# Moving the evacuation of the normalised-input transposes from VectorE to ScalarE in the preparation phase, and delaying the first interleaved max pieces

A Trainium2 kernel in raw Bass, reviewed for correctness before it was run.

## The reference

~~~python
import numpy as np
import jax
import jax.numpy as jnp
def _softmax(x, axis=-1):
    return jax.nn.softmax(x, axis=axis)
def _gelu(x):
    return jax.nn.gelu(x, approximate=True)
def _silu(x):
    return jax.nn.silu(x)
def _sigmoid(x):
    return jax.nn.sigmoid(x)
def _layernorm(x, axis=-1, eps=1e-05):
    m = jnp.mean(x, axis=axis, keepdims=True)
    v = jnp.var(x, axis=axis, keepdims=True)
    return (x - m) / jnp.sqrt(v + eps)
def _scatter_add(tgt, idx, src, axis=0):
    return tgt.at[idx].add(src)
def _segment_sum(src, seg, n):
    return jax.ops.segment_sum(src, seg, n)
kernel_name = 'mk_flamingo_gated_d1_seqx_r4_ca9f71'
def setup_inputs(seed: int=0):
    np.random.seed(seed)
    _w = jnp.asarray
    def _rec_inputs():
        import jax
        import jax.numpy as jnp
        _rk = jax.random.key(seed)
        x = -0.0002928 + 1 * jax.random.normal(jax.random.fold_in(_rk, 1), (4, 512, 256), jnp.float32)
        _lenS = 512 - jax.random.randint(jax.random.fold_in(_rk, 7), (4,), 0, max(1, 512 // 4) + 1, jnp.int32)
        _lenS2 = 1601 - jax.random.randint(jax.random.fold_in(_rk, 8), (4,), 0, max(1, 1601 // 4) + 1, jnp.int32)
        _ctx_512P = jax.random.normal(jax.random.fold_in(_rk, 11), (4, 16, 128), jnp.float32)
        _ctx_512c = jax.random.dirichlet(jax.random.fold_in(_rk, 511), 0.3 * jnp.ones((16,), jnp.float32), (4, 1601))
        _ctx_512t = jnp.einsum('bsk,bkd->bsd', _ctx_512c, _ctx_512P)
        _ctx_512t = _ctx_512t * jax.lax.rsqrt(jnp.mean(jnp.square(_ctx_512t)) + 1e-12) * 0.953939
        ctx_512 = 0.00222621 + 0.99962 * (_ctx_512t + 0.3 * jax.random.normal(jax.random.fold_in(_rk, 611), (4, 1601, 128), jnp.float32))
        _g = jax.random.normal(jax.random.fold_in(_rk, 9001), (2, 1), jnp.float32)
        _g = jnp.sign(_g) * jnp.maximum(jnp.abs(_g), 1.0) + (_g == 0) * 1.0
        g_xattn = _g[0]
        g_ffn = _g[1]
        return (x, ctx_512, g_xattn, g_ffn)
    x, ctx_512, g_xattn, g_ffn = _rec_inputs()
    def _L0_xattn_setup():
        import jax, jax.numpy as jnp
        import numpy as np
        B, T, TC, C, CC, H = (2, 512, 128, 256, 128, 16)
        D = C // H
        def _heads(t):
            b, l, _ = t.shape
            return t.reshape(b, l, H, D).transpose(0, 2, 1, 3)
        key = jax.random.key(seed)
        ks = jax.random.split(key, 18)
        w = lambda k, i, o: jax.random.normal(k, (i, o), jnp.float32) / np.sqrt(i).astype(np.float32)
        return {'x': jax.random.normal(ks[0], (B, T, C), jnp.float32), 'cross_input': jax.random.normal(ks[1], (B, TC, CC), jnp.float32), 'Wk': w(ks[2], C, C), 'bk': jnp.zeros((C,), jnp.float32), 'Wq': w(ks[3], C, C), 'bq': jnp.zeros((C,), jnp.float32), 'Wv': w(ks[4], C, C), 'bv': jnp.zeros((C,), jnp.float32), 'Wck': w(ks[5], CC, C), 'bck': jnp.zeros((C,), jnp.float32), 'Wcq': w(ks[6], C, C), 'bcq': jnp.zeros((C,), jnp.float32), 'Wcv': w(ks[7], CC, C), 'bcv': jnp.zeros((C,), jnp.float32), 'Wp': w(ks[8], C, C), 'bp': jnp.zeros((C,), jnp.float32)}
    _L0_xattn_all = _L0_xattn_setup()
    _L0_xattn_in = {k: v for k, v in _L0_xattn_all.items() if k in ('Wk', 'bk', 'Wq', 'bq', 'Wv', 'bv', 'Wck', 'bck', 'Wcq', 'bcq', 'Wcv', 'bcv', 'Wp', 'bp')}
    del _L0_xattn_all
    def _L0_ffn_setup():
        import jax, jax.numpy as jnp
        import numpy as np
        H, I, E_ROUTED, TOP_K = (256, 704, 7, 2)
        B, S = (4, 512)
        def _expert(h, g, u, d):
            return jnp.einsum('...i,hi->...h', jax.nn.silu(h @ g.T) * (h @ u.T), d)
        key = jax.random.key(seed)
        ks = jax.random.split(key, 10)
        sc = 0.02
        return {'x': jax.random.normal(ks[0], (B, S, H), dtype=jnp.float32), 'sg': jax.random.normal(ks[1], (I, H), dtype=jnp.float32) * sc, 'su': jax.random.normal(ks[2], (I, H), dtype=jnp.float32) * sc, 'sd': jax.random.normal(ks[3], (H, I), dtype=jnp.float32) * sc, 'rg': jax.random.normal(ks[4], (E_ROUTED, I, H), dtype=jnp.float32) * sc, 'ru': jax.random.normal(ks[5], (E_ROUTED, I, H), dtype=jnp.float32) * sc, 'rd': jax.random.normal(ks[6], (E_ROUTED, H, I), dtype=jnp.float32) * sc, 'wr': jax.random.normal(ks[7], (E_ROUTED, H), dtype=jnp.float32) * sc, 'rb': jnp.zeros((E_ROUTED,), dtype=jnp.float32)}
    _L0_ffn_all = _L0_ffn_setup()
    _L0_ffn_in = {k: v for k, v in _L0_ffn_all.items() if k in ('sg', 'su', 'sd', 'rg', 'ru', 'rd', 'wr', 'rb')}
    del _L0_ffn_all
    return {'x': x, 'ctx_512': ctx_512, 'g_xattn': g_xattn, 'g_ffn': g_ffn, 'L0_xattn_Wk': _L0_xattn_in['Wk'], 'L0_xattn_bk': _L0_xattn_in['bk'], 'L0_xattn_Wq': _L0_xattn_in['Wq'], 'L0_xattn_bq': _L0_xattn_in['bq'], 'L0_xattn_Wv': _L0_xattn_in['Wv'], 'L0_xattn_bv': _L0_xattn_in['bv'], 'L0_xattn_Wck': _L0_xattn_in['Wck'], 'L0_xattn_bck': _L0_xattn_in['bck'], 'L0_xattn_Wcq': _L0_xattn_in['Wcq'], 'L0_xattn_bcq': _L0_xattn_in['bcq'], 'L0_xattn_Wcv': _L0_xattn_in['Wcv'], 'L0_xattn_bcv': _L0_xattn_in['bcv'], 'L0_xattn_Wp': _L0_xattn_in['Wp'], 'L0_xattn_bp': _L0_xattn_in['bp'], 'L0_ffn_sg': _L0_ffn_in['sg'], 'L0_ffn_su': _L0_ffn_in['su'], 'L0_ffn_sd': _L0_ffn_in['sd'], 'L0_ffn_rg': _L0_ffn_in['rg'], 'L0_ffn_ru': _L0_ffn_in['ru'], 'L0_ffn_rd': _L0_ffn_in['rd'], 'L0_ffn_wr': _L0_ffn_in['wr'], 'L0_ffn_rb': _L0_ffn_in['rb']}
def reference(x, ctx_512, g_xattn, g_ffn, L0_xattn_Wk, L0_xattn_bk, L0_xattn_Wq, L0_xattn_bq, L0_xattn_Wv, L0_xattn_bv, L0_xattn_Wck, L0_xattn_bck, L0_xattn_Wcq, L0_xattn_bcq, L0_xattn_Wcv, L0_xattn_bcv, L0_xattn_Wp, L0_xattn_bp, L0_ffn_sg, L0_ffn_su, L0_ffn_sd, L0_ffn_rg, L0_ffn_ru, L0_ffn_rd, L0_ffn_wr, L0_ffn_rb):
    import jax
    import jax.numpy as jnp
    def _L0_xattn_ref(x, cross_input, Wk, bk, Wq, bq, Wv, bv, Wck, bck, Wcq, bcq, Wcv, bcv, Wp, bp):
        import jax, jax.numpy as jnp
        import numpy as np
        B, T, TC, C, CC, H = (2, 512, 128, 256, 128, 16)
        D = C // H
        def _heads(t):
            b, l, _ = t.shape
            return t.reshape(b, l, H, D).transpose(0, 2, 1, 3)
        scale = np.float32(1.0 / np.sqrt(D))
        q = _heads(x @ Wq + bq)
        k = _heads(x @ Wk + bk)
        v = _heads(x @ Wv + bv)
        att = jnp.einsum('bhqd,bhkd->bhqk', q, k) * scale
        causal = jnp.tril(jnp.ones((T, T), bool))
        att = jnp.where(causal[None, None], att, -jnp.inf)
        y = jnp.einsum('bhqk,bhkd->bhqd', jax.nn.softmax(att, axis=-1), v)
        qc = _heads(x @ Wcq + bcq)
        kc = _heads(cross_input @ Wck + bck)
        vc = _heads(cross_input @ Wcv + bcv)
        attc = jnp.einsum('bhqd,bhkd->bhqk', qc, kc) * scale
        y = y + jnp.einsum('bhqk,bhkd->bhqd', jax.nn.softmax(attc, axis=-1), vc)
        y = y.transpose(0, 2, 1, 3).reshape(x.shape[0], T, C)
        return y @ Wp + bp
    def _L0_ffn_ref(x, sg, su, sd, rg, ru, rd, wr, rb):
        import jax, jax.numpy as jnp
        import numpy as np
        H, I, E_ROUTED, TOP_K = (256, 704, 7, 2)
        B, S = (4, 512)
        def _expert(h, g, u, d):
            return jnp.einsum('...i,hi->...h', jax.nn.silu(h @ g.T) * (h @ u.T), d)
        shared_out = _expert(x, sg, su, sd)
        logits = x @ wr.T + rb
        probs = jax.nn.softmax(logits, axis=-1)
        scores, idx = jax.lax.top_k(probs, TOP_K)
        scores = scores / scores.sum(axis=-1, keepdims=True)
        w = jnp.sum(scores[..., None] * jax.nn.one_hot(idx, E_ROUTED, dtype=x.dtype), axis=-2)
        out = shared_out
        for e in range(E_ROUTED):
            out = out + w[..., e:e + 1] * _expert(x, rg[e], ru[e], rd[e])
        return out
    x = x + jnp.tanh(g_xattn[0]) * _L0_xattn_ref(_layernorm(x, axis=-1), ctx_512, L0_xattn_Wk, L0_xattn_bk, L0_xattn_Wq, L0_xattn_bq, L0_xattn_Wv, L0_xattn_bv, L0_xattn_Wck, L0_xattn_bck, L0_xattn_Wcq, L0_xattn_bcq, L0_xattn_Wcv, L0_xattn_bcv, L0_xattn_Wp, L0_xattn_bp)
    x = x + jnp.tanh(g_ffn[0]) * _L0_ffn_ref(_layernorm(x, axis=-1), L0_ffn_sg, L0_ffn_su, L0_ffn_sd, L0_ffn_rg, L0_ffn_ru, L0_ffn_rd, L0_ffn_wr, L0_ffn_rb)
    return x
_drawn_inputs = setup_inputs
def setup_inputs(seed=0):
    import zlib
    import numpy as np
    out = dict(_drawn_inputs(seed))
    spreads = {'L0_xattn_bk': (0.0, 2.0),
     'L0_xattn_bq': (0.0, 0.757),
     'L0_xattn_bv': (0.0, 0.1),
     'L0_xattn_bck': (0.0, 2.0),
     'L0_xattn_bcq': (0.0, 0.513),
     'L0_xattn_bcv': (0.0, 0.1),
     'L0_xattn_bp': (0.0, 0.1),
     'L0_ffn_rb': (0.0, 0.8)}
    factors = {'L0_ffn_rg': 3.334,
     'L0_ffn_ru': 3.29,
     'L0_ffn_rd': 3.293,
     'L0_ffn_wr': 4.006,
     'L0_ffn_sg': 2.79}
    for name, (base, spread) in spreads.items():
        noise = np.random.default_rng([zlib.crc32(name.encode()), seed]).standard_normal(out[name].shape)
        drawn = base * np.exp(spread * noise) if base else spread * noise
        out[name] = jnp.asarray(drawn.astype(out[name].dtype))
    for name, factor in factors.items():
        out[name] = (out[name] * factor).astype(out[name].dtype)
    return out
~~~

## The kernel before

This version passed the check below.

Parts that the change does not touch are left out, as marked.

~~~python
from contextlib import ExitStack
import numpy as np
import concourse.bass as bass
from concourse import mybir
F32 = mybir.dt.float32
BF16 = mybir.dt.bfloat16
U32 = mybir.dt.uint32
ACT = mybir.ActivationFunctionType
ALU = mybir.AluOpType
AX_X = mybir.AxisListType.X
P = 128
B, T, C = 4, 512, 256
TC, CC = 1601, 128
H, D = 16, 16
NB = 4
NS = NB + 2
NU = B * H
TT = T // P
NT = B * TT
CT = -(-TC // P)
CTAIL = TC - (CT - 1) * P
VT = TT + CT
NE, I = 7, 704
TOP = 2
E8 = NE + 1
CUTS = [(i, min(P, I - i)) for i in range(0, I, P)]
IT = len(CUTS)
WHOLE, REST = divmod(I, P)
SHARED_CUTS = [(i, min(P, I - i)) for i in range(0, I, P)]
assert len(SHARED_CUTS) == IT == WHOLE + 1 and 2 * REST == P
WE = 4 * I + IT * C
NTOK = B * T
NSLOT = (NTOK * TOP + NE * (P - 1)) // P
SHARED = NE
ROUTE_WIDTHS = [P, P, P, NT, E8 * E8, NSLOT, NSLOT + 1, NT, 1]
ROUTE_COLS = sum(ROUTE_WIDTHS)
ROUTE_AT = [(sum(ROUTE_WIDTHS[:i]), sum(ROUTE_WIDTHS[:i + 1])) for i in range(len(ROUTE_WIDTHS))]
SCALE = float(D) ** -0.5
EPS = 1e-5
LOW = -1e30
KROWS = 6 * D
MROWS = 2
VW = 32
CHUNK = 512
NCH = TC // CHUNK
TAIL = TC - NCH * CHUNK
CROSS_PIECES = [("cross", qt, j) for qt in range(TT) for j in range(NCH)]
MAX_PIECES = (CROSS_PIECES[0:1] + [("tail",), ("left", 1)] + CROSS_PIECES[1:4] + [("diag",)] + CROSS_PIECES[4:11]
              + [("left", 3)] + CROSS_PIECES[11:])
NMAX = len(MAX_PIECES)
NDVE = NMAX - 1
DIAG = MAX_PIECES.index(("diag",))
LEFT = {1: [(1, 0), (2, P)], 3: [(3, 0)]}
X, Y = True, False
GROUPS = [[(X, 0, 0), (X, 1, 512)], [(X, 2, 0), (Y, 0, 512)], [(X, 3, 0), (X, 4, 512)], [(X, 5, 0), (Y, 1, 512)],
          [(X, 6, 0), (X, 7, 512)], [(X, 8, 0), (X, 12, 512)], [(X, 9, 0), (X, 10, 512)],
          [(X, 11, 0), (Y, 2, 512), (Y, 3, 768)]]
BUFFER = [0, 1, 2, 3, 4, 5, 2, 3]
BUF_AT = [2048, 3072, 0, 1024, 4096, 5120]
BUF_END = 6144
NG = len(GROUPS)
PHASES = [[(X, 0), (X, 1), (X, 2), (Y, 0)], [(X, 3), (X, 4), (X, 5), (Y, 1)],
          [(X, 6), (X, 7), (X, 8), (X, 12)], [(X, 9), (X, 10), (X, 11), (Y, 2), (Y, 3)]]
NPH = len(PHASES)
EXPS_BY = [2, 4, 6, NG]
MASKS_BY = [1, 2, 2, TT]
MASKED = [(0, 1), (1, 3), (2, 7), (3, 7)]
WHERE = {(c, kt): BUF_AT[BUFFER[g]] + c0 for g, grp in enumerate(GROUPS) for c, kt, c0 in grp}
NR = 4
VR = 2
NQ = 5
CROSS, SELF, REST_SUMS = (0, 1, 2), 3, 4
CPAD = CT * P
KSIZE, QSIZE = (T + CPAD) // 2, T
BACK = 2
DONE = NMAX - BACK
MAXED = NMAX + DONE
NREDUCED = NU * NDVE - (MAXED - 2)
LN_SUMS_AT, LN_STD_AT, LN_ROWS_AT = [15, 20, 20, 20], [10, 15, 15, 15], [8, 11, 11, 11]
def numbered(order):
    out, maxes, scores = [], 0, 0
    for word in order.split():
# ... lines 83 to 90 left out
        else:
            out.append((word,))
    assert maxes == NMAX and scores == NG
    return out
PE_ORDER = numbered("max score max score max values3 "
                    "max score max score rows max max max values0 "
                    "max max score max score max max values1 "
                    "spare max score max score max rest values2")
FIRST_SCORES = [item for item in PE_ORDER if item[0] == "score" and item[1] < 2]
FIRST_ORDER = FIRST_SCORES + [item for item in PE_ORDER if item not in FIRST_SCORES]
ENTRIES = [item for item in PE_ORDER if item[0] in ("max", "spare", "rest")]
RING = 3
assert len(ENTRIES) % RING == 0
XN_BANK = [0, 1, 4, 5, 6, 7, 4, 5]
GH = P // D
NGRP = NU // GH
BEGUN = GH - 2
TURNS = NGRP - 1
DENS_IN, RECIP_IN, SUMS_IN, OUT_IN, RECIP_AT = 3, 4, 6, 7, 6
assert GH % NR == 0 and BEGUN >= 2
def group_of(u):
    done = u - BEGUN
    return divmod(done, GH) if 0 <= done < GH * TURNS else (None, None)
def run_steps(step):
    for u in range(NU):
        step(u, u % NR, u > 0, u + 1 < NU, u + 2 < NU, *group_of(u))
FIRST_AHEAD = 16
AHEAD = 10
WARM = 28
TURN_AHEAD = 4
PREP_CHUNKS = [(0, 401), (401, 801), (801, 1201), (1201, 1601)]
def width(cross, kt):
    return T if cross else T - kt * P
def program(nc, a):
    ctx = ExitStack()
    with ctx:
        def sb(name, shape, dt=F32):
            return ctx.enter_context(nc.sbuf_tensor(name, shape, dt))
        def sem(name):
            return ctx.enter_context(nc.semaphore(name))
        q_parts = nc.dram_tensor("q_parts", (NU, D, 3, 2 * T), BF16, kind="Internal").ap()
        k_parts = nc.dram_tensor("k_parts", (NU, D, 3, T + TC), BF16, kind="Internal").ap()
        o_parts = nc.dram_tensor("o_parts", (NU, NQ * VW, T), F32, kind="Internal").ap()
        recip_rows = nc.dram_tensor("recip_rows", (NGRP, 2, GH, T), F32, kind="Internal").ap()
        xn_rows = nc.dram_tensor("xn_rows", (NTOK, C), F32, kind="Internal").ap()
        ps = ctx.enter_context(nc.psum_tensor("ps", [P, 7, 512], F32))
        ps7 = ctx.enter_context(nc.psum_tensor("ps7", [P, 512], F32))
        x = sb("x", [P, NT, C])
        xnT = sb("xnT", [P, B, 2, T])
        yT = xnT[:, :, :, :].rearrange("p b k t -> p (b k) t")
        shared = sb("shared", [P, NT * C])
        xn = shared[:, :].rearrange("p (t c) -> p t c", t=NT)
        parts = [("values", NU * VT * D), ("big", B * TC), ("kst", (NR - 1) * KSIZE), ("qst", (NR - 1) * QSIZE),
                 ("vst", VR * VT * VW), ("wq", 6 * C), ("wck", C), ("wv", 2 * C), ("wcv", C), ("res", NB * 512)]
        place, end = {}, 0
        for part, n in parts:
            place[part] = (end, end + n)
            end += n
        arena = sb("arena", [P, max(end, (NE + 1) * WE)])
        def region(part):
            return arena[:, place[part][0]:place[part][1]]
# ... lines 152 to 194 left out
        DW = T // D
# ... lines 196 to 242 left out
        PARTS = 5
# ... lines 244 to 250 left out
        reached = lanes[:, E8 * NT:E8 * NT + NSLOT * (NE - 1)].rearrange("p (i e) -> p i e", i=NSLOT)
        LEAD = NT // 2
        running = lanes[:, 4 * P:4 * P + 2 * (LEAD + NT) * E8].rearrange("p (b t e) -> p b t e", b=2, t=LEAD + NT)
        table_read = lanes[:, 7 * P - 64:7 * P - 64 + PARTS * NSLOT].rearrange("p (w i) -> p w i", w=PARTS)
        table, empty, result_at = [lanes[:, 4 * P + i * NSLOT:4 * P + (i + 1) * NSLOT] for i in range(3)]
        weights = arena[:, 0:(NE + 1) * WE].rearrange("p (e w) -> p e w", e=NE + 1)
        wgus = weights[:, SHARED, 0:4 * I].rearrange("p (k i) -> p k i", k=2)
        wds = weights[:, SHARED, 4 * I:WE].rearrange("p (i c) -> p i c", i=IT)
        LENT = 3
        hT = [h.rearrange("p (i t) -> p i t", i=IT) for h in (
            arena[:, LENT * WE:LENT * WE + IT * T], shared[:, 0:IT * T], work[:, :], shared[:, 0:IT * T])]
        HT_TILES = IT * T // C
        xg = wp
        yt = bv
        QUARTER, PIECE = P // 4, C // 4
        back = bv[:, 2, 0:NSLOT]
        row_at = bv[:, 2, NSLOT:2 * NSLOT].bitcast(U32)
        xgT = work[:, 0:4 * P].rearrange("p (b k t) -> p b k t", b=2, k=2)
        hidT = work[:, 4 * P:4 * P + 2 * WHOLE * P].rearrange("p (b i t) -> p b i t", b=2, i=WHOLE)
        hid_rest = work[:, WHOLE * T:WHOLE * T + 2 * P].rearrange("p (b t) -> p b t", b=2)
        gu_of = weights[:, :, 0:4 * I].rearrange("p e (j k i) -> p e j k i", j=2, k=2)
        HALF = WHOLE - 1
        gu = weights[:, SHARED, 0:4 * HALF * P].rearrange("p (j k i) -> p j k i", j=2, k=2)
        gu_last = weights[:, SHARED, 4 * HALF * P:4 * I].rearrange("p (k i) -> p k i", k=2)
        names = ("loaded first_load bias_load early late masks_load x_first seq1 seq2 seq3 setup_done ln_done std_ready sqrt_done prep_mm prep_freed hi_done mid_done "
                 "split_done scr0 scr1 scr2 scr3 scr4 scr5 stack0 stack1 stack2 stack3 v_ready qk_done exp_done pv_done max_mm max_red diag_in diag_masked diag_max mx_clear mcols_clear "
                 "m_all m_hi m_split rows_tr rows_evac rows_ready masked o_evac o_even o_odd rest_evac rest_even rest_odd parts_free den_in num_in den_half den_sum den_third num_half num_third num_sum recip_done recip_out recip_in y_cross y_self y_done dve_chain "
                 "pool_chain proj_mm xn_turned xn_freed x2_ready tanh_done bias_gated x_biased wr_ready logits_mm logits_out logits_turned gap_ready exp2_done "
                 "first_rows rows_out took_ready counts_mm counts_out lane_ready table_mm table_out "
                 "shared_load routed_load route_load up_mm silu_done h_done rest_zeros down_mm acc_done gathered0 gathered1 xT_ready "
                 "copied up2_mm silu2_done h2_done down2_mm y_ready scattered based routed rows_ready2").split()
        S = {n: sem(n) for n in names}
        scr = [S[f"scr{i}"] for i in range(NS)]
        stack = [S[f"stack{i}"] for i in range(NR)]
        sequence = [S["x_first"], S["seq1"], S["seq2"], S["seq3"]]
        gathered = [S["gathered0"], S["gathered1"]]
        o_written = [S["o_even"], S["o_odd"]]
        rest_written = [S["rest_even"], S["rest_odd"]]
        block = ctx.enter_context(nc.Block())
        def bank_of(*item):
            return (ps[:, 4, :], ps[:, 5, :], ps7[:, :])[ENTRIES.index(item) % RING]
        rows_bank = ps[:, 6, 0:P]
        NPROJ = 6
        def proj_bank(t):
            if t >= 2 * NPROJ:
                return (ps[:, 4, 0:C], ps[:, 5, 0:C], ps[:, 6, 0:C], ps7[:, 0:C])[t % TT]
            return (ps[:, 4, 0:C], ps[:, 5, 0:C], ps7[:, 0:C], ps[:, 2, 0:C], ps[:, 3, 0:C], ps[:, 6, 0:C])[t % NPROJ]
        def xn_bank(n):
            return ps7[:, :] if XN_BANK[n] == 7 else ps[:, XN_BANK[n], :]
# ... lines 300 to 328 left out
        for b in range(1, B):
            later_loads.append((*sequences(b, b + 1), sequence[b]))
            for c0, c1 in ((b * TC, b * TC + TC // 2), (b * TC + TC // 2, (b + 1) * TC)):
                later_loads.append((ctxT[:, c0:c1], a["ctxT"][:, c0:c1], sequence[b]))
            if b == 1:
                later_loads += [(*load, S["masks_load"]) for load in mask_loads]
            if b == B - 2:
                later_loads += [(*load, S["late"]) for load in late_loads]
        FIRST_LOADS, BIASES, EARLY, LOADED, MASKS, LATE = [16 * len(l) for l in (
            first_loads, bias_loads, early_loads, weight_loads, mask_loads, late_loads)]
        def mixed(some, others):
            return [p for _, p in sorted([((i + 0.5) / len(l), p) for l in (some, others) for i, p in enumerate(l)])]
        contexts = [mixed([("split", b, 3, hf, c0, c1) for hf in range(2) for c0, c1 in PREP_CHUNKS],
                          [("value", b, t) for t in range(TT, VT)]) for b in range(B)]
        own = [mixed([("split", b, t, hf, 0, T) for t in range(3) for hf in range(2)],
                     [("value", b, t) for t in range(TT)]) for b in range(B)]
        turns = [[("turn", b, k) for k in range(2)] for b in range(B)]
        sections = [contexts[0][:FIRST_AHEAD] + turns[0] + contexts[0][FIRST_AHEAD:FIRST_AHEAD + TURN_AHEAD]]
        for b in range(B):
            rest = contexts[b][FIRST_AHEAD + TURN_AHEAD if b == 0 else AHEAD:] + (contexts[b + 1][:AHEAD] if b < B - 1 else [])
            section = mixed(rest, own[b])
            if b < B - 1:
                section = section[:-TURN_AHEAD] + turns[b + 1] + section[-TURN_AHEAD:]
            sections.append(section)
        pieces = sections[0] + sections[1] + sections[2] + mixed(
            sections[3] + sections[4], [("max", c // NMAX, c % NMAX) for c in range(MAXED)])
        split_of = {}
        for n, p in enumerate(pieces):
            if p[0] == "split":
                split_of[n] = len(split_of)
        NSPLIT = len(split_of)
        NPREP = 7
        def prep_bank(n):
            return ps[:, (n - len(pieces)) % NPREP, :]
        def prep_clear(eng, bank):
            eng.wait_ge(S["prep_freed"], len(pieces) - NPREP + bank + 1)
        SWITCH = min(s for n, s in split_of.items() if n >= len(sections[0]) + len(sections[1]))
        LOAD_AFTER = [*range(5), *range(6, 6 + 2 * (len(later_loads) - 8), 2)]
        LOAD_AFTER += [max(SWITCH, LOAD_AFTER[-1]) + 6 + 2 * i for i in range(3)]
        def cut_slot(s):
            if s % NS < NB:
                return cut[:, s % NS, :, :]
            at = (0 if s >= SWITCH else B - 1) * TC + (s % NS - NB) * (3 * T // 2)
            return ctxT[:, at:at + 3 * T // 2].bitcast(BF16).rearrange("p (i t) -> p i t", i=3)
        def res_slot(s):
            if s % NS < NB:
                return res[:, s % NS, :]
            b = 0 if s >= SWITCH else B - 1
            return xnT[:, b, s % NS - NB, :]
        def uses(k, before):
            return len(range(k, before, NS))
        FIRST = 1 + max(s for n, s in split_of.items() if pieces[n][1] == 0)
        begin = [min(n for n, p in enumerate(pieces) if p[0] != "max" and p[1] == b) for b in range(B)]
        turn_end = {b: 1 + max(n for n, p in enumerate(pieces) if p[:2] == ("turn", b)) for b in range(B)}
        turn_at = [turn_end[b] - 2 for b in range(B)]
        ROWS_AT = pieces.index(("max", 0, NMAX - 1)) + 8
        REST_OF_FIRST = min(n for n, p in enumerate(pieces) if p[0] == "split" and p[4] >= first_cols
                            or p[0] == "value" and p[2] >= TT and (p[2] - TT + 1) * P > first_cols)
        SETUP = turn_end[1]
        BIAS_AT = []
# ... lines 389 to 399 left out
        def _(sp):
            for dst, src in first_loads:
                sp.dma_start(dst, src).then_inc(S["first_load"], 16)
            for dst, src in bias_loads:
                sp.dma_start(dst, src).then_inc(S["bias_load"], 16)
            for dst, src in early_loads:
                sp.dma_start(dst, src).then_inc(S["early"], 16)
            dst, src = sequences(0, 1)
            sp.dma_start(dst, src).then_inc(S["x_first"], 16)
            for dst, src in weight_loads:
                sp.dma_start(dst, src).then_inc(S["loaded"], 16)
            RUNS = ((0, 48), (48, 80), (80, 96))
            def stack_load(u, r, run, q):
# ... lines 413 to 426 left out
            for n, p in enumerate(pieces):
# ... lines 428 to 432 left out
                if i == 0:
                    for k in range(NS):
                        sp.wait_ge(scr[k], 16 * uses(k, FIRST))
                    sp.wait_ge(S["pool_chain"], 3 * NR)
                    sp.wait_ge(S["setup_done"], 1)
                if 0 <= i < len(first_stacks):
                    stack_load(*first_stacks[i])
                sp.wait_ge(S["split_done"], s + 1)
                sp.dma_start(scratch(b, t, hf, c0, c1), cut_slot(s)[:, :, 0:c1 - c0]).then_inc(scr[s % NS], 16)
                if s == LOAD_AFTER[-3]:
                    for k in range(NB, NS):
                        sp.wait_ge(scr[k], 16 * uses(k, SWITCH))
                if s in LOAD_AFTER:
                    dst, src, landed = later_loads[LOAD_AFTER.index(s)]
# ... lines 447 to 520 left out
            for b in range(B):
                sp.wait_ge(S["ln_done"], NT + TT * (b + 1))
                sp.dma_start(xn_rows[b * T:(b + 1) * T].rearrange("(t p) c -> p t c", p=P),
                             xn[:, b * TT:(b + 1) * TT, :]).then_inc(S["first_rows" if b < B - 1 else "rows_out"], 16)
# ... lines 525 to 547 left out
        def _(pe):
# ... lines 549 to 589 left out
            def max_piece(u, r, c):
                bank_free(u, "max", c)
                v, piece, slot = (u + 1, c + DONE, r + 1) if c < BACK else (u + 2, c - BACK, r + 2)
                max_product(v, slot % NR, piece, bank_of("max", c)).then_inc(S["max_mm"], 1)
            def max_rows(v, out):
                pe.wait_ge(S["m_split"], v + 1)
# ... lines 596 to 598 left out
            for _ in range(WARM):
                pe.matmul(ps7[:, 0:P], mcols[:, :], mcols[:, :], start=True, stop=True)
            pe.wait_ge(S["first_load"], FIRST_LOADS)
            for n, p in enumerate(pieces):
                bk = prep_bank(n)
                if n >= NPREP:
                    pe.wait_ge(S["prep_freed"], n - NPREP + 1)
                b = p[1]
                if n == REST_OF_FIRST:
                    pe.wait_ge(S["early"], EARLY)
                if n == ROWS_AT:
                    max_rows(0, ps7[:, 0:P])
                if b > 0 and n == begin[b]:
                    pe.wait_ge(sequence[b], 48)
                if p[0] == "max":
                    _, v, c = p
                    if v == 0 and c == 0:
                        pe.wait_ge(S["pool_chain"], 3 * NR)
                        pe.wait_ge(S["setup_done"], 1)
                    if c == 0:
                        pe.wait_ge(stack[v], 96)
                    mm = max_product(v, v, c, bk)
                elif p[0] == "turn":
                    if p[2] == 0:
                        pe.wait_ge(S["loaded"], LOADED)
                        pe.wait_ge(S["ln_done"], TT * (b + 1))
                    mm = layer_turn(bk, b, p[2])
                elif p[0] == "split":
                    _, _, t, hf, c0, c1 = p
                    if t < 3:
                        pe.wait_ge(S["prep_freed"], turn_end[b])
                        for k in range(2):
                            mm = pe.matmul(bk, wq[:, t, k, hf * P:(hf + 1) * P], xnT[:, b, k, :],
# ... lines 632 to 635 left out
                else:
# ... lines 637 to 641 left out
                    else:
                        k0 = (t - TT) * P
                        kn = min(P, TC - k0)
                        mm = pe.matmul(bk[0:kn, 0:C], ctxT[:, b * TC + k0:b * TC + k0 + kn], wcv[:, :],
                                       start=True, stop=True)
                mm.then_inc(S["prep_mm"], 1)
            def score(u, r, g, i):
                cross, kt, c0 = GROUPS[g][i]
# ... lines 650 to 730 left out
            def turn_logits():
# ... lines 732 to 734 left out
                mm.then_inc(S["logits_turned"], 1)
            pe.wait_ge(S["late"], LATE)
            pe.wait_ge(S["max_red"], NREDUCED)
            pe.wait_ge(S["rows_evac"], NU)
# ... lines 739 to 751 left out
            def turn_xn(b):
                pe.wait_ge(S["ln_done"], NT + TT * (b + 1))
                if b > 0:
                    pe.wait_ge(S["x2_ready"], NT)
# ... lines 756 to 828 left out
            def expert_of(i):
                return pe.value_load(tile_expert[0:1, bass.ds(i, 1)], min_val=0, max_val=NE - 1)
            def turn(i, b):
                up_main(i, b, 0)
                e = expert_of(i - 1)
# ... lines 834 to 889 left out
        def _(act):
            def deviations(k, b0, b1):
                act.wait_ge(S["std_ready"], k)
                act.activation(sd[:, b0 * TT:b1 * TT], sd[:, b0 * TT:b1 * TT], ACT.Sqrt).then_inc(S["sqrt_done"], 1)
            def first_part(n):
                _, b, t, hf, c0, c1 = pieces[n]
                s = split_of[n]
                act.wait_ge(S["prep_mm"], n + 1)
                if s >= NS:
                    act.wait_ge(scr[s % NS], 16 * (s // NS))
                act.activation(cut_slot(s)[:, place_of(t)[0], 0:c1 - c0], prep_bank(n)[:, 0:c1 - c0], ACT.Identity,
                               bias=bqk[:, t, hf:hf + 1]).then_inc(S["hi_done"], 1)
            def second_part(n):
                _, b, t, hf, c0, c1 = pieces[n]
                s = split_of[n]
                act.wait_ge(S["prep_freed"], n + 1)
                act.activation(cut_slot(s)[:, place_of(t)[1], 0:c1 - c0], res_slot(s)[:, 0:c1 - c0], ACT.Copy
                               ).then_inc(S["mid_done"], 1)
            def rows_out(v, out):
                act.wait_ge(S["rows_tr"], v + 1)
                if v:
                    act.wait_ge(S["rows_ready"], v * 16)
                act.activation(rowst[:, :], out[0:MROWS * 2 * TT, 0:P], ACT.Copy).then_inc(S["rows_evac"], 1)
            def rows_load(v, r):
                act.wait_ge(S["rows_evac"], v + 1)
                act.dma_start(qst[r][KROWS:KROWS + MROWS, :, :].rearrange("p i t -> p (i t)"), rowst[:, :]
                              ).then_inc(S["rows_ready"], 16)
            act.wait_ge(S["mcols_clear"], 1)
            act.activation(warm[:, :], mcols[:, 0:1], ACT.Sqrt)
            act.wait_ge(S["bias_load"], BIASES)
            splits = sorted(split_of)
            first_part(splits[0])
            for n, n_next in zip(splits, splits[1:]):
                first_part(n_next)
                second_part(n)
                if n < ROWS_AT <= n_next:
                    rows_out(0, ps7)
                    rows_load(0, 0)
                for b in range(B):
                    if n < turn_at[b] - LN_STD_AT[b] <= n_next:
                        deviations(1 + b, b, b + 1)
                        if b == B - 1:
                            act.activation(warm[:, :], gates[:, 0:1], ACT.Exp)
                if n < SETUP + 7 <= n_next:
                    act.wait_ge(S["masks_load"], MASKS)
                    act.activation(tg[:, :], gates[:, :], ACT.Tanh).then_inc(S["tanh_done"], 1)
            second_part(splits[-1])
            def diag_out(u):
                act.wait_ge(S["max_mm"], u * NMAX + (BACK + DIAG + 1))
                act.wait_ge(S["diag_max"], u + 2)
                act.activation(router[:, 0:T], bank_of("max", BACK + DIAG), ACT.Copy).then_inc(S["diag_in"], 1)
            def rest_out(u):
                act.wait_ge(S["pv_done"], u * NPH + 3)
                if u >= 2:
                    act.wait_ge(rest_written[u % 2], 16 * (u // 2))
                act.activation(restsb[u % 2][P - VW:P, :], bank_of("rest")[P - VW:P, :], ACT.Copy).then_inc(S["rest_evac"], 1)
            def sums_out(u):
                v = u - 1
                act.wait_ge(S["pv_done"], u * NPH)
                if v >= 2:
                    act.wait_ge(o_written[v % 2], 16 * (v // 2))
                act.activation(osb[v % 2], ps[:, 6, :], ACT.Copy).then_inc(S["o_evac"], 1)
            def step(u, r, prev, nxt, nxt2, group=None, h=None):
                for g in range(NG):
# ... lines 954 to 985 left out
            def xn_out(b):
                for n in (2 * b, 2 * b + 1):
                    act.wait_ge(S["xn_turned"], n + 1)
                    act.activation(xnT[:, b, n % 2, :], xn_bank(n), ACT.Copy).then_inc(S["xn_freed"], 1)
            def shared_silu(tb, it0=0, it1=IT):
                for it, (i0, m) in [*enumerate(SHARED_CUTS)][it0:it1]:
# ... lines 992 to 1015 left out
            act.wait_ge(S["logits_mm"], 1)
            act.activation(logit_rows, ps7[:, :], ACT.Copy).then_inc(S["logits_out"], 1)
            shared_silu(1, 2, IT)
            act.wait_ge(S["gap_ready"], 1)
# ... lines 1020 to 1025 left out
            act.wait_ge(S["table_mm"], 8)
            act.activation(table_read.rearrange("p w i -> p (w i)"), ps7[:, 0:PARTS * NSLOT], ACT.Copy).then_inc(S["table_out"], 1)
            def expert_of(i):
                return act.value_load(tile_expert[0:1, bass.ds(i, 1)], min_val=0, max_val=NE - 1)
            def copy_main(e, j):
                act.activation(gu[:, j:j + 1, :, :], gu_of[:, bass.ds(e, 1), j, :, 0:HALF * P], ACT.Copy).then_inc(S["copied"], 1)
            def copy_last(e):
                w = HALF * P
                act.activation(gu_last[:, :, 0:P + REST].unsqueeze(1), gu_of[:, bass.ds(e, 1), 0, :, w:I], ACT.Copy)
                act.activation(gu_last[:, :, P + REST:2 * P].unsqueeze(1), gu_of[:, bass.ds(e, 1), 1, :, w + P:I], ACT.Copy)
                act.activation(gu_last[:, :, 2 * P:3 * P].unsqueeze(1), gu_of[:, bass.ds(e, 1), 1, :, w:w + P], ACT.Copy
                               ).then_inc(S["copied"], 1)
            def turn(i, b, ahead=True):
                if ahead:
                    e = expert_of(i + 1)
# ... lines 1041 to 1062 left out
        def _(pool):
# ... lines 1064 to 1087 left out
            for n, p in enumerate(pieces):
# ... lines 1089 to 1093 left out
                if s:
                    pool.wait_ge(S["split_done"], s)
                for v in range(2):
                    if n_before < pieces.index(("max", v, DIAG)) + 7 <= n:
                        diag_mask(v)
                n_before = n
                pool.wait_ge(S["mid_done"], s + 1)
                pool.tensor_tensor(cut_slot(s)[:, place_of(t)[2], 0:w], res_slot(s)[:, 0:w],
                                   cut_slot(s)[:, place_of(t)[1], 0:w], ALU.subtract).then_inc(S["split_done"], 1)
                if n in BIAS_AT:
                    tile = BIAS_AT.index(n)
                    pool.wait_ge(S["bias_gated"], 1)
                    pool.wait_ge(S["ln_done"], (tile // TT + 1) * TT)
                    pool.wait_ge(S["split_done"], s + 1)
                    pool.tensor_tensor(x[:, tile, :], x[:, tile, :], bv[:, 2, :], ALU.add).then_inc(S["x_biased"], 1)
                    pool.wait_ge(S["x_biased"], tile + 1)
# ... lines 1110 to 1130 left out
            def outputs(j):
# ... lines 1132 to 1138 left out
                pool.wait_ge(S["y_done"], j + 1)
                pool.nop(nofuse=True).then_inc(S["parts_free"], 1)
            def mask(u, n0, n1):
                for n in range(n0, n1):
# ... lines 1143 to 1164 left out
            for v in range(2):
                if n_before < pieces.index(("max", v, DIAG)) + 7:
                    diag_mask(v)
            pool.wait_ge(S["prep_freed"], len(pieces))
            value_copy(0, 0)
            pool.wait_ge(S["v_ready"], 1)
            fill_rows(NR - 1, 3 * NR)
            pool.nop(nofuse=True).then_inc(S["parts_free"], 1)
            run_steps(step)
            den_sums(NGRP - 1)
# ... lines 1175 to 1208 left out
        def _(dve):
# ... lines 1210 to 1218 left out
            def variances(t0, t1):
                for t in range(t0, t1 - 1):
                    dve.bn_aggr(mv[:, t, :], st[:, t, :])
                link(dve.bn_aggr(mv[:, t1 - 1, :], st[:, t1 - 1, :]))
                dve.tensor_scalar(sd[:, t0:t1], mv[:, t0:t1, 1], EPS, None, ALU.add).then_inc(S["std_ready"], 1)
            def scale_rows(t):
                dve.tensor_scalar(xn[:, t, :], x[:, t, :], mv[:, t, 0:1], rs[:, t:t + 1],
                                  ALU.subtract, ALU.mult).then_inc(S["ln_done"], 1)
            def reduce_bank(v, c, out):
                piece = MAX_PIECES[c]
# ... lines 1229 to 1238 left out
            def reduce_piece(u, c):
                dve.wait_ge(S["max_mm"], u * NMAX + (c + 1))
                v, piece = (u + 1, c + DONE) if c < BACK else (u + 2, c - BACK)
                reduce_bank(v, piece, bank_of("max", c)).then_inc(S["max_red"], 1)
            def diag_reduce(v):
                dve.wait_ge(S["diag_masked"], v + 1)
                if v:
                    dve.wait_ge(S["m_all"], v)
                dve.tensor_reduce(mx[:, 0, :, 2], diag, AX_X, ALU.max).then_inc(S["diag_max"], 1)
            def max_parts(v, i):
                if i == 0:
                    if v:
                        dve.wait_ge(S["max_red"], (v + 1) * NDVE - (MAXED - 2))
                        dve.wait_ge(S["m_split"], v)
                    dve.wait_ge(S["diag_max"], v + 1)
                    dve.tensor_reduce(mneg[:, :, :], mx[:, :, :, :], AX_X, ALU.max).then_inc(S["m_all"], 1)
                if i == 1:
                    dve.wait_ge(S["m_all"], v + 1)
                    dve.tensor_scalar(mparts[:, 0, :, :], mneg[:, :, :], -1.0, None, ALU.mult).then_inc(S["m_hi"], 1)
                if i == 2:
                    dve.wait_ge(S["m_hi"], v + 1)
                    dve.scalar_tensor_tensor(out=mparts[:, 1, :, :], in0=mneg[:, :, :], scalar=-1.0,
                                             in1=mparts[:, 0, :, :], op0=ALU.mult, op1=ALU.subtract
                                             ).then_inc(S["m_split"], 1)
            dve.wait_ge(S["bias_load"], BIASES)
            dve.wait_ge(S["pool_chain"], 1)
            dve.wait_ge(S["mcols_clear"], 1)
            dve.wait_ge(S["mx_clear"], 1)
            for n, p in enumerate(pieces):
                bk = prep_bank(n)
                b = p[1]
                for later in range(B):
# ... lines 1271 to 1277 left out
                    if ahead == LN_ROWS_AT[later]:
                        dve.wait_ge(S["sqrt_done"], 1 + later)
                        link(dve.reciprocal(rs[:, t0:t0 + TT], sd[:, t0:t0 + TT]))
                    if 0 <= LN_ROWS_AT[later] - ahead < TT:
                        scale_rows(t0 + LN_ROWS_AT[later] - ahead)
                if n == SETUP:
                    dve.wait_ge(S["loaded"], LOADED)
                    dve.wait_ge(S["masks_load"], MASKS)
                    dve.tensor_copy(identb[:, :], ident[:, :]).then_inc(S["setup_done"], 1)
                if n == SETUP + 12:
                    dve.wait_ge(S["tanh_done"], 1)
                    dve.tensor_scalar(bv[:, 2, :], bv[:, 2, :], tg[:, 0:1], None, ALU.mult).then_inc(S["bias_gated"], 1)
                dve.wait_ge(S["prep_mm"], n + 1)
                if p[0] == "max":
                    _, v, c = p
                    if (v, c) == (0, NMAX - 1):
                        diag_reduce(0)
                    if c == DIAG:
                        if v:
                            dve.wait_ge(S["diag_max"], v)
                        dve.tensor_copy(router[:, 0:T], bk).then_inc(S["diag_in"], 1)
                        dve.wait_ge(S["diag_in"], v + 1)
                        dve.nop().then_inc(S["prep_freed"], 1)
                    else:
                        reduce_bank(v, c, bk).then_inc(S["prep_freed"], 1)
                    if (v, c) == (0, NMAX - 1):
                        dve.wait_ge(S["prep_freed"], n + 1)
                        for i in range(3):
                            max_parts(0, i)
                elif p[0] == "turn":
                    if b == B - 1:
                        dve.wait_ge(S["split_done"], SWITCH)
                    dve.tensor_copy(xnT[:, b, p[2], :], bk).then_inc(S["prep_freed"], 1)
                elif p[0] == "split":
                    _, _, t, hf, c0, c1 = p
                    s = split_of[n]
                    dve.wait_ge(S["hi_done"], s + 1)
                    if s >= NS:
                        dve.wait_ge(S["split_done"], s - NS + 1)
                    dve.scalar_tensor_tensor(out=res_slot(s)[:, 0:c1 - c0], in0=bk[:, 0:c1 - c0],
                                             scalar=bqk[:, t, hf:hf + 1], in1=cut_slot(s)[:, place_of(t)[0], 0:c1 - c0],
                                             op0=ALU.add, op1=ALU.subtract).then_inc(S["prep_freed"], 1)
                else:
                    t = p[2]
                    kn = CTAIL if t == VT - 1 else P
                    dve.tensor_tensor(v_all[0:kn, b * H:(b + 1) * H, t, :],
                                      bk[0:kn, 0:C].rearrange("p (h d) -> p h d", h=H),
                                      bv[0:kn, 0 if t < TT else 1, :].rearrange("p (h d) -> p h d", h=H),
                                      ALU.add).then_inc(S["prep_freed"], 1)
            def reciprocals(j):
                dve.wait_ge(S["den_sum"], j + 1)
                dve.reciprocal(recip[:, :, :], den[:, 2:4, :]).then_inc(S["recip_done"], 1)
            def step(u, r, prev, nxt, nxt2, group=None, h=None):
                for c in range(NMAX):
                    if c == 0 and nxt:
                        diag_reduce(u + 1)
                    if c != BACK + DIAG and (nxt if c < BACK else nxt2):
# ... lines 1335 to 1341 left out
            def shared_hidden(tb, it0=0, it1=IT):
                for it, (i0, m) in [*enumerate(SHARED_CUTS)][it0:it1]:
# ... lines 1344 to 1347 left out
                    dve.tensor_tensor(h, h, up, ALU.mult).then_inc(S["h_done"], 1)
            dve.wait_ge(S["late"], LATE)
            link(dve.memset(wr_cols[:, :, :], 0.0))
            dve.tensor_copy(wr_cols[:, :, 0:NE], wr[:, :, :]).then_inc(S["wr_ready"], 1)
# ... lines 1352 to 1359 left out
            def tail_scale(t):
                if t % TT == 0:
                    dve.wait_ge(S["sqrt_done"], 1 + B + t // TT)
                    link(dve.reciprocal(rs[:, t:t + TT], sd[:, t:t + TT]))
                scale_rows(t)
# ... lines 1365 to 1397 left out
            link(dve.memset(lg[:, :, NE:E8], -3e38))
            dve.wait_ge(S["late"], LATE)
            dve.wait_ge(S["logits_turned"], 1)
            for b in range(B):
# ... lines 1402 to 1524 left out
            def result(i, b, first):
# ... lines 1526 to 1528 left out
                dve.tensor_scalar(yt[:, b, :], result_bank(b), slot_weight[:, bass.ds(i, 1)], None, ALU.mult
                                  ).then_inc(S["y_ready"], 1)
            def turn(i, b, first):
                rows_turned(i + 1, 1 - b)
                hidden(i, b)
# ... lines 1534 to 1562 left out
def kernel(**inputs):
# ... lines 1564 to 1604 left out
    aps = {k: nc.dram_tensor("in_" + k, v.shape, F32, kind="ExternalInput").ap() for k, v in arrays.items()}
    aps["out"] = nc.dram_tensor("out", (NTOK + P, C), F32, kind="ExternalOutput").ap()
# ... lines 1607 to 1610 left out
~~~

## The change

In the preparation phase VectorE evacuates most pieces, so the two PSUM-to-SBUF copies per batch that bring the transposed layer-norm output into `xnT` are given to ScalarE. ScalarE issues them at their place between the splits and signals `turn_out`. VectorE then only passes the piece on by raising `prep_freed`, so every existing wait keeps its meaning. In addition, the max products of the first two units start `MAX_AHEAD = 4` pieces later, which gives their stacked operands more time to arrive.

~~~diff
--- before.py
+++ after.py
@@ -115,8 +115,9 @@
     for u in range(NU):
         step(u, u % NR, u > 0, u + 1 < NU, u + 2 < NU, *group_of(u))
 FIRST_AHEAD = 16
 AHEAD = 10
+MAX_AHEAD = 4
 WARM = 28
 TURN_AHEAD = 4
 PREP_CHUNKS = [(0, 401), (401, 801), (801, 1201), (1201, 1601)]
 def width(cross, kt):
@@ -271,9 +272,9 @@
         gu_of = weights[:, :, 0:4 * I].rearrange("p e (j k i) -> p e j k i", j=2, k=2)
         HALF = WHOLE - 1
         gu = weights[:, SHARED, 0:4 * HALF * P].rearrange("p (j k i) -> p j k i", j=2, k=2)
         gu_last = weights[:, SHARED, 4 * HALF * P:4 * I].rearrange("p (k i) -> p k i", k=2)
-        names = ("loaded first_load bias_load early late masks_load x_first seq1 seq2 seq3 setup_done ln_done std_ready sqrt_done prep_mm prep_freed hi_done mid_done "
+        names = ("turn_out loaded first_load bias_load early late masks_load x_first seq1 seq2 seq3 setup_done ln_done std_ready sqrt_done prep_mm prep_freed hi_done mid_done "
                  "split_done scr0 scr1 scr2 scr3 scr4 scr5 stack0 stack1 stack2 stack3 v_ready qk_done exp_done pv_done max_mm max_red diag_in diag_masked diag_max mx_clear mcols_clear "
                  "m_all m_hi m_split rows_tr rows_evac rows_ready masked o_evac o_even o_odd rest_evac rest_even rest_odd parts_free den_in num_in den_half den_sum den_third num_half num_third num_sum recip_done recip_out recip_in y_cross y_self y_done dve_chain "
                  "pool_chain proj_mm xn_turned xn_freed x2_ready tanh_done bias_gated x_biased wr_ready logits_mm logits_out logits_turned gap_ready exp2_done "
                  "first_rows rows_out took_ready counts_mm counts_out lane_ready table_mm table_out "
@@ -349,10 +350,11 @@
             section = mixed(rest, own[b])
             if b < B - 1:
                 section = section[:-TURN_AHEAD] + turns[b + 1] + section[-TURN_AHEAD:]
             sections.append(section)
-        pieces = sections[0] + sections[1] + sections[2] + mixed(
-            sections[3] + sections[4], [("max", c // NMAX, c % NMAX) for c in range(MAXED)])
+        last = sections[3] + sections[4]
+        pieces = sections[0] + sections[1] + sections[2] + last[:MAX_AHEAD] + mixed(
+            last[MAX_AHEAD:], [("max", c // NMAX, c % NMAX) for c in range(MAXED)])
         split_of = {}
         for n, p in enumerate(pieces):
             if p[0] == "split":
                 split_of[n] = len(split_of)
@@ -916,11 +918,20 @@
                               ).then_inc(S["rows_ready"], 16)
             act.wait_ge(S["mcols_clear"], 1)
             act.activation(warm[:, :], mcols[:, 0:1], ACT.Sqrt)
             act.wait_ge(S["bias_load"], BIASES)
+            def turned_out(n):
+                _, b, k = pieces[n]
+                act.wait_ge(S["prep_mm"], n + 1)
+                if b == B - 1:
+                    act.wait_ge(S["split_done"], SWITCH)
+                act.activation(xnT[:, b, k, :], prep_bank(n), ACT.Copy).then_inc(S["turn_out"], 1)
             splits = sorted(split_of)
             first_part(splits[0])
             for n, n_next in zip(splits, splits[1:]):
+                for m in range(n + 1, n_next):
+                    if pieces[m][0] == "turn":
+                        turned_out(m)
                 first_part(n_next)
                 second_part(n)
                 if n < ROWS_AT <= n_next:
                     rows_out(0, ps7)
@@ -1304,11 +1315,11 @@
                         dve.wait_ge(S["prep_freed"], n + 1)
                         for i in range(3):
                             max_parts(0, i)
                 elif p[0] == "turn":
-                    if b == B - 1:
-                        dve.wait_ge(S["split_done"], SWITCH)
-                    dve.tensor_copy(xnT[:, b, p[2], :], bk).then_inc(S["prep_freed"], 1)
+                    dve.wait_ge(S["turn_out"], 2 * b + p[2] + 1)
+                    dve.wait_ge(S["prep_freed"], n)
+                    dve.nop().then_inc(S["prep_freed"], 1)
                 elif p[0] == "split":
                     _, _, t, hf, c0, c1 = p
                     s = split_of[n]
                     dve.wait_ge(S["hi_done"], s + 1)
~~~

## The check

The check is the build for the chip, then a run in the instruction-level simulator with its race detector on. The run must end, and the outputs must be finite and agree with the reference within bounds. The ways it can end:

A. it passes
B. a data race: two accesses to the same memory (SBUF, PSUM or DRAM) that nothing orders, a PSUM bank conflict among them
C. a semaphore race: a wait that different increments can meet, or an increment or clear that is not ordered with a wait and can change what the wait sees
D. deadlock or hang: instructions wait on each other for ever, whether the build finds the cycle, the simulator stops, or the run times out
E. NaN or inf turns up in an output or on the way
F. wrong values: finite, but they differ from the reference by more than the check allows
G. a read of memory that was never written or still holds another tile's data, or an access out of bounds
H. the build refuses the kernel: no space, an operand or instruction that the hardware rules do not allow, or a check of the builder such as low-precision accumulation
I. the chip stops the program with an error

## The review, before the run

**The hand-over through VectorE.** This is the riskiest place, because `dve.nop().then_inc(S["prep_freed"], 1)` replaces an increment that came with a finished copy. By the Trainium skill's "PSUM — Partial Sum Buffer", a nop is a sequencer instruction, and its increment may overtake work in flight.
- `dve.wait_ge(S["prep_freed"], n)` stands before the nop, so every earlier increment has landed and the count cannot run out of order.
- `dve.wait_ge(S["turn_out"], 2 * b + p[2] + 1)` ties the nop to ScalarE's completed copy.
- ScalarE raises `turn_out` eight times, in batch and half order. The thresholds are 1 to 8.
- The old diag branch already raises `prep_freed` from a nop.

**PSUM bank of a turn.** PE writes it and raises `prep_mm`. ScalarE waits for `n + 1`, reads, and raises `turn_out`. VectorE then raises `prep_freed`, and PE reuses the bank at piece n+7 only after `prep_freed` reaches n+1. VectorE no longer touches this bank, so two readers cannot collide there.

**xnT.**
- Projection splits still wait for `prep_freed >= turn_end[b]`, which now follows ScalarE's write transitively.
- For batch 3 the region served as `res_slot` for splits before SWITCH. ScalarE now makes the wait `split_done >= SWITCH`, which covers Pool's reads, VectorE's writes and ScalarE's own reads.
- Later `res_slot` writes by VectorE into batch 0 follow its `turn_out` waits.

**Does ScalarE reach every turn?** Turns are found with `range(n + 1, n_next)`. Batch 0 has them at 16 and 17, between splits 14 and 19. Batch 1 has them at 39 and 40, between 37 and 43. Batch 3 has them at 119 and 121, between 116 and 126. No turn lies before the first split or after the last.

**Deadlock.** `turned_out(m)` runs after `first_part(n)` and before `second_part(n)`.
- It needs PE at m, so `prep_freed >= m - 6`. Those pieces need `hi_done` of splits up to n, already issued, or an earlier turn.
- PE's turn needs `ln_done`, and so a `deviations` call earlier in ScalarE's order. Batch 0 takes it between splits 3 and 6.
- Batch 3 has `turn_at` 120 and its threshold at 105, where a split lies. VectorE waits for `sqrt_done` at 109, well inside the seven-bank window.

**The shifted max pieces.** There are still 162 pieces: 22 + 23 + 33 + 4 + 80. Split order, SWITCH and FIRST do not change, and `prep_bank` and `prep_clear` depend only on the length.
- The first max moves from n=79 to n=83, after four more preparation pieces, so its `stack` wait is easier.
- `("max", 1, 0)` moves to 125, still between the same two splits as before, so the second stack load keeps its margin.
- `("max", 0, DIAG)` is at 99. Pool masks at split 110, and `diag_reduce(0)` runs at 123.
- `ROWS_AT` becomes 131, after `m_split` from piece 123.
- At the layer-norm points for batch 3 the same 15 and 18 section pieces precede as before, so the DMA waits there do not tighten.
- A max piece falls between the two batch-3 turns, as it did before, and `turn_at` still points at it.
- Equal positions in `mixed` at the new merge compare tuples whose first strings differ, so sorting cannot fail.

**Build and numerics.** One semaphore is added to a little over a hundred. `ACT.Copy` from an fp32 bank into `xnT[:, b, k, :]` has the form `xn_out` already uses. The values stay fp32, and the skill's "ScalarE: Activation LUTs" places copy in every table set.

**Least trusted place.** The least certain part is the omitted code that builds `BIAS_AT` and times the stack loads, because the max shift moves absolute piece numbers. The relative order of splits and turns there is unchanged, and twelve splits still follow the batch-3 turns. The next least certain is the VectorE nop hand-over, closed by its two waits.

Chances: A 89%, B 3%, C 2%, D 3%, E 0.5%, F 1%, G 0.5%, H 0.5%, I 0.5%.

Forecast: A

## The result

The version passed the check. It also gave the right result on a Trainium2 chip.

## An earlier try

An earlier version of this change failed with a semaphore race:

~~~text
SemaphoreRace: DVE (I-17764) increments semaphore 116:prep_freed from 16 to 17 and is not ordered after PE (I-1258)'s wait for it >= 13, which can be met by DVE (I-17754) (incremented it to 13) and also by this update: on hardware the wait may pass after either.
~~~

From that version to this one:

~~~diff
--- before.py
+++ after.py
@@ -1311,18 +1311,19 @@
                         dve.nop().then_inc(S["prep_freed"], 1)
                     else:
                         reduce_bank(v, c, bk).then_inc(S["prep_freed"], 1)
                     if (v, c) == (0, NMAX - 1):
                         dve.wait_ge(S["prep_freed"], n + 1)
                         for i in range(3):
                             max_parts(0, i)
                 elif p[0] == "turn":
                     dve.wait_ge(S["turn_out"], 2 * b + p[2] + 1)
+                    dve.wait_ge(S["prep_freed"], n)
                     dve.nop().then_inc(S["prep_freed"], 1)
                 elif p[0] == "split":
                     _, _, t, hf, c0, c1 = p
                     s = split_of[n]
                     dve.wait_ge(S["hi_done"], s + 1)
                     if s >= NS:
                         dve.wait_ge(S["split_done"], s - NS + 1)
                     dve.scalar_tensor_tensor(out=res_slot(s)[:, 0:c1 - c0], in0=bk[:, 0:c1 - c0],
                                              scalar=bqk[:, t, hf:hf + 1], in1=cut_slot(s)[:, place_of(t)[0], 0:c1 - c0],
~~~

## Which parts matter

Each of these was run through the same check:

- the change without its part at lines 1308 to 1310 (from `if b == B - 1:`) of the kernel before: failed with a data race ("PsumBankConflict: PSUM bank conflict (core 0): Activation READ(ps) and the earlier DVE READ(ps) both use PSUM bank 1, partitions 0-31, and nothing orders them: the earlier instruction is DVE instruction #31 and engine Activation is only synchronized with DVE instructions through #26. Two engines may not access one 2048-byte PSUM bank within the same 32-partition quadrant at the same time, reads included and whether or not their bytes overlap (here partitions 0-127 on DVE and 0-127 on Activation): the bank is one single-ported RAM per partition and the ha")

## Why

**The count of `prep_freed`.** Every existing wait reads this semaphore as "all pieces up to this one are freed". PE waits for `n - NPREP + 1`, and ScalarE's `second_part` waits for `n + 1`. That reading needs the increments to land in piece order. The change makes a turn's increment come from a nop, which need not complete behind VectorE's arithmetic still in flight.

The earlier try, which lacked one line, shows the slip. `FIRST_AHEAD = 16` puts the first turn at piece 16, so its nop makes the count 17. In the turn branch VectorE waited only for `turn_out` before that nop.
- ScalarE's route to that `turn_out` passes `second_part(11)`, which waits for `prep_freed >= 12`. By count, the splits before the turn are 1, 3, 6, 9, 11 and 14, and `second_part(14)` comes only after the turns.
- So twelve increments are known to have landed, and those of pieces 12 to 15 are not. The nop could itself be the thirteenth.
- PE's wait for 13 stands before piece 19, since 19 - 7 + 1 = 13. Piece 19 reuses the bank of piece 12, which VectorE might still be reading.

The tool names exactly this: an increment "from 16 to 17" against a wait "for it >= 13". The added line `dve.wait_ge(S["prep_freed"], n)` makes the nop wait until all n earlier increments have landed. It was the only difference between the failing and the passing version.

The older nop in the diag branch needs no such line and passed before. It waits for `diag_in`, raised by VectorE's own `tensor_copy` just before it. The likely reason this suffices is that this copy comes after the earlier VectorE work on the same engine. `turn_out` comes from ScalarE and does not cover the latest of that work.

**The bank of a turn.** PE writes it and ScalarE reads it after `act.wait_ge(S["prep_mm"], n + 1)`. The `turn_out` wait before the nop holds back the freeing until that read is complete. VectorE must no longer read the bank itself. With the part at lines 1308 to 1310 left out, both engines copied the same bank after the same kind of PE signal. The run failed with a conflict between an Activation read and a DVE read in bank 1. With 162 pieces, (16 - 162) mod 7 is 1, so the first turn fits. The message does not name the piece.

**The batch-3 part of `xnT`.** Before `SWITCH`, `res_slot` uses it as scratch. The wait `split_done >= SWITCH` moved with the copy into `turned_out`, ahead of the write. There it puts ScalarE's write behind Pool's reads of those residuals. The `scr` waits that ScalarE makes in `first_part` for later splits may already imply this order, since the DMAs behind them are issued after `split_done`. No run left the wait out.

**Progress.** ScalarE takes the turns after `first_part(n)` and before `second_part(n)`. For split n VectorE needs `hi_done`, already issued. Its `split_done` wait reaches six splits back. So no printed wait before the turn needs the later `second_part(n)`.

**Later max pieces.** The four preparation pieces placed ahead of the mixing shift piece numbers, with the total still 162, but `prep_bank`, `ROWS_AT` and the split order are computed from the list itself.

**Not settled.** No run isolates the `turn_out` wait, the moved `split_done` wait or `MAX_AHEAD = 4`. No timing is shown, so whether the move saves time is open.

## On a chip

The chip run gave the right result, so correctness is shown for that run, though one run does not exercise every relative timing of the engines. The page "PSUM — Partial Sum Buffer" of the Trainium skill says that a nop's increment can fire while earlier engine work is in flight, which is why the ordering must come from the waits and not from a lucky run.

## The review in hindsight

The forecast was right, and the deciding step was the first one checked: "`dve.wait_ge(S["prep_freed"], n)` stands before the nop, so every earlier increment has landed and the count cannot run out of order." The earlier try without that line failed with a race on this very count. The bank step, "VectorE no longer touches this bank, so two readers cannot collide there", was confirmed by the run that left that part out.

One supporting line is weak: "The old diag branch already raises `prep_freed` from a nop." That nop waits for `diag_in`, raised by VectorE's own `tensor_copy`. The turn's nop waits for a ScalarE signal, so the precedent alone proves nothing. The earlier try's turn branch also ended in such a nop and failed.

## What to carry to other kernels

When an engine's real work moves elsewhere and a nop keeps its increment on a shared counting semaphore, check that the nop is also ordered after all earlier increments of that count, as here by a wait for them. A wait on the other engine's completion protects the moved buffer but does not by itself order the count. Find the lowest threshold that the early increment could meet and name the buffer which that wait releases. Also check that the old engine no longer touches the PSUM bank without an order against the new one, because unordered reads by two engines of one bank in the same 32-partition quadrant already conflict.
